# A change to a kernel

A Trainium2 kernel in raw Bass. Each change is traced through the code before it is run; then its result is given, and at the end why.

## The inputs

The reference program's inputs, by name, type and shape:

~~~text
L0_attn_inputs: float32 [32, 256, 128]
L0_attn_Wq: float32 [128, 64]
L0_attn_Wk: float32 [128, 64]
L0_attn_Wg1: float32 [128, 16]
L0_attn_Wg2: float32 [16, 64]
L0_attn_Wv: float32 [128, 128]
L0_attn_Wg: float32 [128, 128]
L0_attn_bg: float32 [128]
L0_attn_Wo: float32 [128, 128]
L0_ffn_router_w: float32 [8, 128]
L0_ffn_w1: float32 [8, 128, 256]
L0_ffn_w2: float32 [8, 256, 128]
~~~

## The kernel

This version passes the check below. Parts that the changes do not touch are left out, as marked.

~~~python
from contextlib import ExitStack
import concourse.bass as bass
from concourse import mybir
ALU = mybir.AluOpType
ACT = mybir.ActivationFunctionType
AX_X = mybir.AxisListType.X
F32 = mybir.dt.float32
F16 = mybir.dt.float16
U32 = mybir.dt.uint32
I32 = mybir.dt.int32
P = 128
TILES = 4
TOK = TILES * P
HEADS, DK, DV = 16, 4, 8
KW = HEADS * DK
SW = HEADS * DK * DV
EXPERTS = 8
FH = 2
GATE_NORM = 16.0
EPS = 1e-5
CQ, CK, CG, CV, CO, CR, CW = 0, 64, 128, 192, 320, 448, 456
PAIRS = [(a, c) for a in range(EXPERTS) for c in range(a + 1, EXPERTS)]
NC = len(PAIRS)
NT = 64
SLOTS = (NT * P + NC * (P - 1)) // P
SPARE = SLOTS - NT
REGION = NT * P + P
WORDS = 131
PA, PB, TOKEN = 128, 129, 130
RING = 10
FIRST_STEP = 3
LENT = 2
LAST_PASS_STEP = 15
GROUPS = 4
GT = NT // GROUPS
GB = GT // TILES
BACK = 4
def gla_moe_kernel(nc, x, Wq, Wk, Wg1, Wg2, Wv, Wg, bg, Wo, router_w, w1, w2, out):
    blocks = x.shape[0] * x.shape[1] // TOK
    assert blocks * TILES == NT
    slots = nc.dram_tensor("slots", [NC * REGION + SPARE * P, WORDS], F32)
    mixed = nc.dram_tensor("mixed", [NT * P, P], F32)
    xb = x.rearrange("(n s) (c p) d -> n c p s d", s=2, p=P)
    ob = out.rearrange("(n s) (c p) d -> n c p s d", s=2, p=P)
    gb = mixed.rearrange("(n s c p) d -> n c p s d", s=2, c=2, p=P)
    with ExitStack() as ctx:
        def sb(name, shape, dt=F32):
            return ctx.enter_context(nc.sbuf_tensor(name, shape, dt))
        def sem(name):
            return ctx.enter_context(nc.semaphore(name))
        def ps(name, shape=(P, 512), dt=F32):
            return ctx.enter_context(nc.psum_tensor(name, list(shape), dt))
        h_ps = [ps(f"h_ps{i}") for i in range(2)]
        y_ps = [ps(f"y_ps{i}") for i in range(2)]
        turn_ps = ps("turn_ps", (P, 1024), F16)
        state_ps = ps("state_ps")
        misc_ps = [ps(f"misc_ps{i}") for i in range(2)]
        logit_ps, route_ps = (h_ps[0], y_ps[0]), h_ps[1]
        xs = sb("xs", [P, NT, P])
        row = sb("row", [P, NT, WORDS])
        xt = [sb(f"xt{b}", [P, 2, TOK], F16) for b in range(blocks)]
        wall_hi, wall_lo = sb("wall_hi", [P, CW], F16), sb("wall_lo", [P, CW], F16)
        w1_hi = [sb(f"w1_hi{f}", [P, EXPERTS * P], F16) for f in range(FH)]
        w1_lo = [sb(f"w1_lo{f}", [P, EXPERTS * P], F16) for f in range(FH)]
        w2_sb = [sb(f"w2_sb{f}", [P, EXPERTS * P]) for f in range(FH)]
        wo = sb("wo", [P, P])
        ident, ident16 = sb("ident", [P, P]), sb("ident16", [P, P], F16)
        tri, decay_sum, same_head = sb("tri", [P, P]), sb("decay_sum", [P, P]), sb("same_head", [P, 2, P])
        ones16, late_half, early_half = sb("ones16", [P, P], F16), sb("late_half", [P, 1]), sb("early_half", [P, 1])
        bg_two, ones_two = sb("bg_two", [2, P], F16), sb("ones_two", [2, P], F16)
        minus_half = sb("minus_half", [P, GT])
        expert_at, row_at, pad_at = sb("expert_at", [1, 2 * P], I32), sb("row_at", [1, P], I32), sb("pad_at", [1, NC], I32)
        place_u = sb("place_u", [P, NT], U32)
        proj = [sb(f"proj{i}", [P, TILES, CR]) for i in range(2)]
        q_dec, k_dec = sb("q_dec", [P, TILES, KW]), sb("k_dec", [P, TILES, KW])
        kg_neg, log_g = sb("kg_neg", [P, TILES, KW]), sb("log_g", [P, TILES, KW])
        e_pos, e_neg = sb("e_pos", [P, TILES, KW]), sb("e_neg", [P, TILES, KW])
        o_var, o_r = sb("o_var", [P, TILES * HEADS]), sb("o_r", [P, TILES * HEADS])
        o_ve, o_ln = sb("o_ve", [P, TILES * HEADS]), sb("o_ln", [P, TILES * HEADS])
        span_dec, past, q_turned = sb("span_dec", [P, 1]), sb("past", [P, 2, P]), sb("q_turned", [P, P])
        kv = [sb(f"kv{i}", [P, SW]) for i in range(4)]
        gate_t = sb("gate_t", [P, TILES, P])
        with ExitStack() as early:
            def eb(name, shape, dt=F32):
                return early.enter_context(nc.sbuf_tensor(name, shape, dt))
            w1_raw = eb("w1_raw", [P, EXPERTS, 256])
            wall = eb("wall", [P, CW])
            wg1_in, wg2_in, router_in = eb("wg1_in", [P, 16]), eb("wg2_in", [16, KW]), eb("router_in", [EXPERTS, P])
            wg1_t, vmean, bg_row = eb("wg1_t", [16, P]), eb("vmean", [P, HEADS]), eb("bg_row", [1, P])
            first_half = eb("first_half", [P, P])
            bg_hi, bg_lo = eb("bg_hi", [1, P], F16), eb("bg_lo", [1, P], F16)
            pad = eb("pad", [P, WORDS])
            stats = [eb(f"stats{i}", [P, GT, 6]) for i in range(2)]
            mean_sum, mean_gap, var_sum, gap_sq, var_all, var_eps = (
                eb(n, [P, GT]) for n in ("mean_sum", "mean_gap", "var_sum", "gap_sq", "var_all", "var_eps"))
            rstd, shift = [eb(f"rstd{i}", [P, GT]) for i in range(2)], [eb(f"shift{i}", [P, GT]) for i in range(2)]
            xn = [eb(f"xn{i}", [P, TILES, P]) for i in range(4)]
            rev, code28, iota_p = eb("rev", [P, EXPERTS]), eb("code28", [P, NC]), eb("iota_p", [P, 1])
            step_a, step_b, full = eb("step_a", [P, NC]), eb("step_b", [P, NC]), eb("full", [NC, NT])
            before, upto = eb("before", [P, P], F16), eb("upto", [NC, 2 * NC], F16)
            token = eb("token", [P, NT], I32)
            logit, hit, hit_w, pick = (eb(n, [P, GT, EXPERTS]) for n in ("logit", "hit", "hit_w", "pick"))
            max1, max2, rank1, rank2, gap, gap_t, first, rank_a, rank_b, code, prod_a, share = (
                eb(n, [P, GT]) for n in ("max1", "max2", "rank1", "rank2", "gap", "gap_t", "first", "rank_a", "rank_b",
                                         "code", "prod_a", "share"))
            is_pair, upto_now = eb("is_pair", [P, GT, NC], F16), eb("upto_now", [P, GT, NC], F16)
            group, seen = eb("group", [P, GB + 1, NC], F16), eb("seen", [P, NC], F16)
            class_at, class_row, class_col = eb("class_at", [P, NC]), eb("class_row", [P, NC]), eb("class_col", [NC, 1])
            count, fills, tiles_of, tiles_row, pad_f = (
                eb("count", [NC, 1]), eb("fills", [NC, NT]), eb("tiles_of", [NC, 1]), eb("tiles_row", [NC, P], F16),
                eb("pad_f", [NC, 1]))
            group_base, place = eb("group_base", [P, GB, NC]), eb("place", [P, GT, NC])
            place_f = eb("place_f", [P, GT])
            ended, skip, took_a, took_b, took_r = (eb(n, [P, NC]) for n in ("ended", "skip", "took_a", "took_b", "took_r"))
            row_sum, expert_f = eb("row_sum", [P, 1]), eb("expert_f", [P, 3])
        slot = [sb(f"slot{i}", [P, WORDS]) for i in range(RING)]
        slot_t = [sb(f"slot_t{i}", [P, 2 * P], F16) for i in range(3)]
        h_act = [sb(f"h_act{i}", [P, 512]) for i in range(3)]
        ya = [sb(f"ya{i}", [P, P]) for i in range(2)]
        mix = [sb(f"mix{i}", [P, 2, P]) for i in range(2)]
        mix_t = [sb(f"mix_t{i}", [P, 2, P]) for i in range(2)]
        silu = [sb(f"silu{i}", [P, 2, P]) for i in range(RING // 2)]
        qs = [sb(f"qs{i}", [P, SW]) for i in range(2)]
        o, o_sq = sb("o", [P, TILES, P]), sb("o_sq", [P, TILES, P])
        o_n, go = sb("o_n", [P, TILES, P]), sb("go", [P, TILES, P])
        gate = [sb(f"gate{i}", [P, TILES, P]) for i in range(2)]
        go_t = sb("go_t", [P, TOK])
        back = [sb(f"back{i}", [P, TILES, P]) for i in range(BACK)]
        x_loaded = [sem(f"x_loaded{b}") for b in range(blocks)]
        w_small, w1_loaded, w2_loaded, pad_stored = sem("w_small"), sem("w1_loaded"), sem("w2_loaded"), sem("pad_stored")
        consts, pad_made, tokens_made, w1_high, w1_split = (
            sem("consts"), sem("pad_made"), sem("tokens_made"), sem("w1_high"), sem("w1_split"))
        wprep, wprep_pe, split_done, bg_split = sem("wprep"), sem("wprep_pe"), sem("split_done"), sem("bg_split")
        bias_ready = sem("bias_ready")
        ln_step, rstd_done, shift_done, hi_done, lo_done = (
            sem("ln_step"), sem("rstd_done"), sem("shift_done"), sem("hi_done"), sem("lo_done"))
        xn_done, stats_done = sem("xn_done"), sem("stats_done")
        xt_turned, xt_done, logits_done = sem("xt_turned"), sem("xt_done"), sem("logits_done")
        route, table, gap_done, gap_t_done = sem("route"), sem("table"), sem("gap_done"), sem("gap_t_done")
        counted, totals_done, tiles_counted, fills_summed, experts_known, experts_turned, table_done, places_done = (
            sem("counted"), sem("totals_done"), sem("tiles_counted"), sem("fills_summed"), sem("experts_known"),
            sem("experts_turned"), sem("table_done"), sem("places_done"))
        pads_known, tokens_kept = sem("pads_known"), sem("tokens_kept")
        sent = [sem(f"sent{b}") for b in range(blocks)]
        proj_done, proj_copied = sem("proj_done"), sem("proj_copied")
        kg_neg_done, kg_exp_done, kg_ln_done, log_g_done = (
            sem("kg_neg_done"), sem("kg_exp_done"), sem("kg_ln_done"), sem("log_g_done"))
        decay_done, e_done, q_done, k_done = sem("decay_done"), sem("e_done"), sem("q_done"), sem("k_done")
        kv_done, state_done = sem("kv_done"), sem("state_done")
        past_summed, past_done, q_turned_done, crossed, cross_added = (
            sem("past_summed"), sem("past_done"), sem("q_turned_done"), sem("crossed"), sem("cross_added"))
        qs_done, o_done, o_sq_done, o_var_done, o_ve_done, o_ln_done, o_r_done = (
            sem("qs_done"), sem("o_done"), sem("o_sq_done"), sem("o_var_done"), sem("o_ve_done"), sem("o_ln_done"),
            sem("o_r_done"))
        gate_t_done, gate_done, o_n_done, go_done = sem("gate_t_done"), sem("gate_done"), sem("o_n_done"), sem("go_done")
        go_turned, go_t_done, wo_done, attn_done = sem("go_turned"), sem("go_t_done"), sem("wo_done"), sem("attn_done")
        slot_loaded = [sem(f"slot_loaded{i}") for i in range(RING)]
        slot_turned, slot_t_done, up_done, gelu_done, down_done = (
            sem("slot_turned"), sem("slot_t_done"), sem("up_done"), sem("gelu_done"), sem("down_done"))
        ya_done, mix_done, mix_t_done, silu_done = sem("ya_done"), sem("mix_done"), sem("mix_t_done"), sem("silu_done")
        mixed_out = [sem(f"mixed_out{i}") for i in range(RING)]
        back_loaded, gated_back, summed, stored = (
            [sem(f"back_loaded{i}") for i in range(BACK)], [sem(f"gated_back{i}") for i in range(BACK)], sem("summed"),
            sem("stored"))
        PROJ_SLOTS = (0, 1, 4, 5)
        STATE_SLOTS = (0, 2, 3, 4)
        PAIRS_OF_SLOTS = (SLOTS + 1) // 2
        STEPS = blocks + 2
        CONSTS = 45
        def wait(eng, s, value):
            if value > 0:
                eng.wait_ge(s, value)
        def units(step, e, ahead):
            u = 8 * (step - FIRST_STEP) + e + ahead
            return u if 0 <= u < SLOTS else None
        def last_pass(step, e):
            def due(b):
                return max(8 * LAST_PASS_STEP + b // 2, 8 * (b + 3))
            return [b for b in range(blocks) if min(due(b), 8 * STEPS - 1) == 8 * step + e]
        def last_of_pair(v):
            return min(2 * v + 2, SLOTS)
        def row_hi(t):
            return row[:, t, 0:P // 2].bitcast(F16)
        def row_lo(t):
            return row[:, t, P // 2:P].bitcast(F16)
        def lent(b):
            return 1 <= b < LENT
        ROUTE = 33
        LAST_UNIT_STEP = FIRST_STEP + (SLOTS + 7) // 8
        block = ctx.enter_context(nc.Block())
        @block.sync
        def _(sp):
            def load_x(b):
                for c in range(2):
                    t = TILES * b + 2 * c
                    sp.dma_start(xs[:, t:t + 2, :], xb[b, c]).then_inc(x_loaded[b], 16)
            load_x(0)
            for dst, src in ((wall[:, CQ:CQ + KW], Wq), (wall[:, CK:CK + KW], Wk), (wall[:, CV:CV + P], Wv),
                             (wall[:, CO:CO + P], Wg), (wg1_in[:, :], Wg1), (wg2_in[:, :], Wg2),
                             (router_in[:, :], router_w), (wo[:, :], Wo),
                             (bg_row[:, :], bg.rearrange("(a n) -> a n", a=1))):
                sp.dma_start(dst, src).then_inc(w_small, 16)
            for b in range(1, blocks):
                load_x(b)
            sp.dma_start(w1_raw[:, :, :], w1.rearrange("e d f -> d e f")).then_inc(w1_loaded, 16)
            for f in range(FH):
                sp.dma_start(w2_sb[f][:, :].rearrange("p (e d) -> p e d", d=P),
                             w2[:, f * P:(f + 1) * P, :].rearrange("e p d -> p e d")).then_inc(w2_loaded, 16)
            sp.wait_ge(bg_split, 2)
            sp.dma_start(bg_two[0:1, :], bg_hi[:, :]).then_inc(bias_ready, 16)
            sp.dma_start(bg_two[1:2, :], bg_lo[:, :]).then_inc(bias_ready, 16)
            sp.wait_ge(pad_made, 2)
            for i in range(SPARE):
                sp.dma_start(slots[NC * REGION + i * P:NC * REGION + (i + 1) * P, :], pad[:, :]).then_inc(pad_stored, 16)
            sp.wait_ge(pads_known, 1)
            for c in range(NC):
                at = sp.value_load(pad_at[0:1, c:c + 1], min_val=0, max_val=NC * REGION - P)
                sp.dma_start(slots[bass.ds(at, P), :], pad[:, :]).then_inc(pad_stored, 16)
            sp.wait_ge(table_done, 1)
            sp.wait_ge(pad_stored, 16 * (SPARE + NC))
            for b in range(blocks):
                sp.wait_ge(sent[b], 16 * TILES)
            for u in range(SLOTS):
                wait(sp, mixed_out[u % RING], 16 * (u // RING))
                at = sp.value_load(row_at[0:1, u:u + 1], min_val=0, max_val=NC * REGION + (SPARE - 1) * P)
                sp.dma_start(slot[u % RING][:, :], slots[bass.ds(at, P), :]).then_inc(slot_loaded[u % RING], 16)
            for i in range(RING):
                sp.wait_ge(mixed_out[i], 16 * ((SLOTS - i + RING - 1) // RING))
            def load_back(b):
                wait(sp, summed, b - BACK + 1)
                for c in range(2):
                    sp.dma_start(back[b % BACK][:, 2 * c:2 * c + 2, :], gb[b, c]).then_inc(back_loaded[b % BACK], 16)
            def store(b):
                sp.wait_ge(summed, b + 1)
                for c in range(2):
                    t = TILES * b + 2 * c
                    sp.dma_start(ob[b, c], xs[:, t:t + 2, :]).then_inc(stored, 16)
            for b in range(blocks + BACK):
                if b >= BACK:
                    store(b - BACK)
                if b < blocks:
                    load_back(b)
            sp.wait_ge(stored, 16 * 2 * blocks)
        def outer(eng, b, i):
            if i == 0:
                wait(eng, k_done, b + 1)
                wait(eng, state_done, 4 * b)
            kk = k_dec[:, i, :].rearrange("p (h a k) -> p h a k", h=HEADS, a=1).broadcast_to([P, HEADS, DV, DK])
            vv = proj[b % 2][:, i, CV:CV + P].rearrange("p (h v a) -> p h v a", h=HEADS, a=1).broadcast_to([P, HEADS, DV, DK])
            eng.tensor_tensor(kv[i][:, :].rearrange("p (h v k) -> p h v k", h=HEADS, v=DV), kk, vv,
                              ALU.mult).then_inc(kv_done, 1)
        def key_decay(eng, b):
            wait(eng, e_done, 3 * b + 3)
            wait(eng, past_summed, b)
            wait(eng, kv_done, 4 * b)
            eng.tensor_tensor(k_dec[:, :, :], proj[b % 2][:, :, CK:CK + KW], e_neg[:, :, :], ALU.mult).then_inc(k_done, 1)
        def query_decay(eng, b):
            wait(eng, qs_done, 4 * b)
            eng.tensor_tensor(q_dec[:, :, :], proj[b % 2][:, :, CQ:CQ + KW], e_pos[:, :, :], ALU.mult).then_inc(q_done, 1)
        def gate_out(eng, m):
            wait(eng, o_n_done, m + 1)
            wait(eng, gate_done, m + 1)
            wait(eng, go_turned, m)
            eng.tensor_tensor(go[:, :, :], o_n[:, :, :], gate[m % 2][:, :, :], ALU.mult).then_inc(go_done, 1)
        def gate_back(eng, b):
            eng.wait_ge(attn_done, b + 1)
            eng.wait_ge(back_loaded[b % BACK], 16 * 2 * (b // BACK + 1))
            eng.tensor_tensor(back[b % BACK][:, :, :], back[b % BACK][:, :, :], row[:, TILES * b:TILES * b + TILES, 0:P],
                              ALU.mult).then_inc(gated_back[b % BACK], 1)
        @block.gpsimd
        def _(pool):
# ... lines 272 to 278 left out
            pool.memset(seen[:, :], 0.0).then_inc(consts, 1)
            pool.iota(class_at[:, :], [[REGION, NC]], base=-1, channel_multiplier=0,
                      allow_small_or_imprecise_dtypes=True).then_inc(consts, 1)
            pool.iota(class_col[:, :], [[0, 1]], base=0, channel_multiplier=REGION,
                      allow_small_or_imprecise_dtypes=True).then_inc(consts, 1)
            pool.iota(rev[:, :], [[-1, EXPERTS]], base=EXPERTS, channel_multiplier=0,
                      allow_small_or_imprecise_dtypes=True).then_inc(consts, 1)
            pool.iota(code28[:, :], [[1, NC]], base=1 - NC, channel_multiplier=0,
                      allow_small_or_imprecise_dtypes=True).then_inc(consts, 1)
            pool.iota(iota_p[:, :], [[0, 1]], base=0, channel_multiplier=1,
                      allow_small_or_imprecise_dtypes=True).then_inc(consts, 1)
            pool.iota(full[:, :], [[P, NT]], base=0, channel_multiplier=0,
                      allow_small_or_imprecise_dtypes=True).then_inc(consts, 1)
            made += 8
            pool.wait_ge(consts, made)
            for m, op, base_, rows, cols, n, fill in (
# ... lines 295 to 298 left out
                    (before, ALU.is_ge, -1, -1, 1, P, 0.0)):
                pool.affine_select(out=m[:, :], in_=m[:, :], compare_op=op, fill=fill, base=base_,
                                   pattern=[[cols, n]], channel_multiplier=rows).then_inc(consts, 1)
                made += 1
            for s, base_ in ((0, 0), (1, -KW)):
                m = same_head[:, s, :]
                pool.affine_select(out=m, in_=m, compare_op=ALU.is_ge, fill=0.0, base=base_,
                                   pattern=[[-DK, HEADS], [0, DV]], channel_multiplier=1).then_inc(consts, 1)
                made += 1
            for half, base_ in ((upto[:, 0:NC], 0), (upto[:, NC:2 * NC], -1)):
                pool.affine_select(out=half, in_=half, compare_op=ALU.is_ge, fill=0.0, base=base_,
                                   pattern=[[1, NC]], channel_multiplier=-1).then_inc(consts, 1)
                made += 1
            for i in range(NC - 1):
                (a0, c0), (a1, c1) = PAIRS[i], PAIRS[i + 1]
                if a1 != a0:
                    pool.memset(step_a[:, i:i + 1], float(P * (a1 - a0))).then_inc(consts, 1)
                    pool.memset(step_b[:, i:i + 1], float(P * (c1 - c0))).then_inc(consts, 1)
                    made += 2
            pool.memset(step_b[:, NC - 1:NC], 0.0).then_inc(consts, 1)
            made += 1
            pool.wait_ge(consts, made)
            for s, base_ in ((0, DK - 1), (1, KW + DK - 1)):
                m = same_head[:, s, :]
                pool.affine_select(out=m, in_=m, compare_op=ALU.is_ge, fill=0.0, base=base_,
                                   pattern=[[DK, HEADS], [0, DV]], channel_multiplier=-1).then_inc(consts, 1)
                made += 1
            assert made == CONSTS, made
            def rstd_of(g):
                wait(pool, ln_step, 6 * g + 6)
                wait(pool, xn_done, GB * (g - 1))
                pool.tensor_tensor(rstd[g % 2][:, :], var_eps[:, :], minus_half[:, :], ALU.pow).then_inc(rstd_done, 1)
            def send(g, first_tile, last_tile):
                pool.wait_ge(places_done, g + 1)
                for t in range(GT * g + first_tile, GT * g + last_tile):
                    pool.indirect_dma_start(slots[:, :], bass.IndirectOffsetOnAxis(place_u[:, t:t + 1], 0), row[:, t, :],
                                            None).then_inc(sent[t // TILES], 16)
            pool.iota(token[:, :], [[TOK, blocks], [P, 2], [2 * P, 2]], base=0, channel_multiplier=1).then_inc(tokens_made, 1)
            rstd_of(0)
            pool.wait_ge(pad_made, 1)
            pool.iota(pad[:, TOKEN:TOKEN + 1].bitcast(I32), [[0, 1]], base=NT * P, channel_multiplier=0).then_inc(pad_made, 1)
            rstd_of(1)
            send(0, 0, GT // 2)
            rstd_of(2)
            send(0, GT // 2, GT)
            send(1, 0, GT // 2)
            rstd_of(3)
            send(1, GT // 2, GT)
            for f in range(FH):
                pool.wait_ge(w1_high, f + 1)
                pool.tensor_tensor(w1_lo[f][:, :].rearrange("p (e n) -> p e n", n=P), w1_raw[:, :, f * P:(f + 1) * P],
                                   w1_hi[f][:, :].rearrange("p (e n) -> p e n", n=P), ALU.subtract).then_inc(w1_split, 1)
            send(2, 0, GT)
            key_decay(pool, 0)
            query_decay(pool, 0)
            for i in range(TILES):
                outer(pool, 0, i)
            send(3, 0, GT)
            def send_back(u):
                wait(pool, silu_done, u // 2 + 1)
                pool.indirect_dma_start(mixed[:, :], bass.IndirectOffsetOnAxis(slot[u % RING][:, TOKEN:TOKEN + 1].bitcast(U32), 0),
                                        silu[u // 2 % (RING // 2)][:, u % 2, :], None, bounds_check=NT * P - 1,
                                        oob_is_err=False).then_inc(mixed_out[u % RING], 16)
            for k in range(STEPS):
                for e in range(8):
                    u = units(k, e, -4)
                    if u is not None:
                        send_back(u)
                    if LENT <= k - 1 < blocks and e < 2:
                        outer(pool, k - 1, 2 + e)
                    if LENT <= k - 1 < blocks and e == 7:
                        gate_out(pool, k - 1)
                    if LENT <= k < blocks and e == 6:
                        key_decay(pool, k)
                        outer(pool, k, 0)
                        query_decay(pool, k)
                    if LENT <= k < blocks and e == 7:
                        outer(pool, k, 1)
                    for b in last_pass(k, e):
                        if b % 2 == 1:
                            gate_back(pool, b)
        @block.scalar
        def _(act):
            def high(b):
                wait(act, xn_done, b + 1)
                act.activation(row[:, TILES * b:TILES * b + TILES, 0:P // 2].bitcast(F16), xn[b % 4][:, :, :],
                               ACT.Copy).then_inc(hi_done, 1)
            def normal(b):
                wait(act, shift_done, b // GB + 1)
                wait(act, lo_done, b - 3)
                for j in range(TILES):
                    t = b % GB * TILES + j
                    i = act.activation(xn[b % 4][:, j, :], xs[:, TILES * b + j, :], ACT.Identity,
                                       bias=shift[b // GB % 2][:, t:t + 1], scale=rstd[b // GB % 2][:, t:t + 1])
                i.then_inc(xn_done, 1)
            def gap_tanh(g):
                act.wait_ge(gap_done, g + 1)
                wait(act, route, ROUTE * (g - 1) + 19)
                act.activation(gap_t[:, :], gap[:, :], ACT.Tanh, scale=0.5).then_inc(gap_t_done, 1)
            def keep_turned(b):
                wait(act, xt_turned, b + 1)
                act.activation(xt[b][:, :, :].rearrange("p c t -> p (c t)"), turn_ps[:, :], ACT.Copy).then_inc(xt_done, 1)
            def copy_proj(n, i):
                wait(act, proj_done, 4 * n + i + 1)
                wait(act, kv_done, 4 * (n - 2) + i + 1)
                if i == 0:
                    wait(act, gate_done, n - 1)
                    wait(act, q_done, n - 1)
                    wait(act, log_g_done, n - 1)
                act.activation(proj[n % 2][:, i, :], misc_ps[i % 2][:, 0:CR], ACT.Copy).then_inc(proj_copied, 1)
            def exponentials(m, b, n):
                act.preload_act_table_set("natural_log_exp_and_others")
                if m is not None:
                    wait(act, o_ve_done, m + 1)
                    wait(act, o_r_done, m)
                    act.activation(o_ln[:, :], o_ve[:, :], ACT.Ln).then_inc(o_ln_done, 1)
                if n is not None:
                    wait(act, kg_neg_done, n + 1)
                    wait(act, kg_ln_done, n)
                    act.activation(kg_neg[:, :, :], kg_neg[:, :, :], ACT.Exp).then_inc(kg_exp_done, 1)
                if b is not None:
                    wait(act, decay_done, b + 1)
                    wait(act, q_done, b)
# ... lines 422 to 425 left out
                    act.activation(span_dec[:, :], misc_ps[0][:, TILES * KW:TILES * KW + 1], ACT.Exp,
                                   scale=1.0 / GATE_NORM).then_inc(e_done, 1)
                if m is not None:
                    wait(act, o_ln_done, m + 1)
                    wait(act, o_n_done, m)
                    act.activation(o_r[:, :], o_ln[:, :], ACT.Exp, scale=-0.5).then_inc(o_r_done, 1)
                if n is not None:
                    wait(act, kg_exp_done, n + 1)
                    act.activation(kg_neg[:, :, :], kg_neg[:, :, :], ACT.Ln, bias=1.0).then_inc(kg_ln_done, 1)
            def gelu(u):
                wait(act, up_done, u + 1)
                wait(act, down_done, u - 2)
                act.activation(h_act[u % 3][:, :], h_ps[u % 2][:, :], ACT.Gelu).then_inc(gelu_done, 1)
            def weigh_first(u):
                wait(act, down_done, u + 1)
                wait(act, mix_done, u - 1)
                act.activation(ya[u % 2][:, :], y_ps[u % 2][:, 0:P], ACT.Copy,
                               scale=slot[u % RING][:, PA:PA + 1]).then_inc(ya_done, 1)
            def silu_tanh(v):
                wait(act, mix_done, last_of_pair(v))
                wait(act, silu_done, v - 1)
                n = last_of_pair(v) - 2 * v
                act.activation(mix_t[v % 2][:, 0:n, :], mix[v % 2][:, 0:n, :], ACT.Tanh, scale=0.5).then_inc(mix_t_done, 1)
            def turned_query(b):
                wait(act, past_summed, b + 1)
                wait(act, crossed, b)
                act.activation(q_turned[:, :], misc_ps[1][:, P:2 * P], ACT.Copy).then_inc(q_turned_done, 1)
            def step(k):
                for e in range(8):
                    if units(k, e, 0) is not None:
                        gelu(units(k, e, 0))
                    if units(k, e, -1) is not None:
                        weigh_first(units(k, e, -1))
                    u = units(k, e, -2)
                    if u is not None and (u % 2 == 1 or u == SLOTS - 1):
                        silu_tanh(u // 2)
                    if 1 <= k <= blocks and e == 0:
                        turned_query(k - 1)
                    if 1 <= k <= blocks and e == 6:
# ... lines 465 to 467 left out
                        wait(act, o_var_done, m)
                        act.activation(o_sq[:, :, :], o[:, :, :], ACT.Square).then_inc(o_sq_done, 1)
                    if 2 <= k <= blocks + 1:
                        m = k - 2
                        if e == 2:
                            wait(act, go_turned, m + 1)
                            wait(act, wo_done, m)
                            act.activation(go_t[:, :], misc_ps[0][:, :], ACT.Copy).then_inc(go_t_done, 1)
                        if e == 6:
                            wait(act, wo_done, m + 1)
# ... lines 478 to 488 left out
                    if e == 6 and k <= blocks:
                        exponentials(k - 1 if k >= 1 else None, k if k < blocks else None, k + 1 if k + 1 < blocks else None)
            for b in range(blocks + 1):
                if b < blocks:
# ... lines 493 to 505 left out
                if b == 15:
                    exponentials(None, None, 0)
            for k in range(STEPS):
                step(k)
        @block.vector
        def _(dve):
            def split_small():
                dve.wait_ge(w_small, 16 * 9)
                dve.tensor_reduce(vmean[:, :], wall[:, CV:CV + P].rearrange("p (h v) -> p h v", v=DV), AX_X,
                                  ALU.add).then_inc(wprep, 1)
                dve.tensor_scalar(wall[:, CK:CK + KW], wall[:, CK:CK + KW], DK ** -0.5, None, ALU.mult).then_inc(wprep, 1)
                dve.tensor_copy(bg_hi[:, :], bg_row[:, :]).then_inc(bg_split, 1)
                dve.wait_ge(consts, CONSTS)
# ... lines 519 to 536 left out
            def stats_of(b):
                dve.wait_ge(x_loaded[b], 16 * 2)
                for j in range(TILES):
                    i = dve.bn_stats(stats[b // GB % 2][:, b % GB * TILES + j, :], xs[:, TILES * b + j, :])
                i.then_inc(stats_done, 1)
# ... lines 542 to 556 left out
            def shift_of(g):
                wait(dve, rstd_done, g + 1)
                wait(dve, xn_done, GB * (g - 1))
                dve.scalar_tensor_tensor(out=shift[g % 2][:, :], in0=mean_sum[:, :], scalar=-0.5, in1=rstd[g % 2][:, :],
                                         op0=ALU.mult, op1=ALU.mult).then_inc(shift_done, 1)
            def low(b):
                wait(dve, hi_done, b + 1)
                dve.tensor_tensor(row[:, TILES * b:TILES * b + TILES, P // 2:P].bitcast(F16), xn[b % 4][:, :, :],
                                  row[:, TILES * b:TILES * b + TILES, 0:P // 2].bitcast(F16), ALU.subtract).then_inc(lo_done, 1)
            def negative_abs(n):
                wait(dve, proj_copied, 4 * n + 4)
                wait(dve, log_g_done, n)
                kg = proj[n % 2][:, :, CG:CG + KW]
                dve.scalar_tensor_tensor(out=kg_neg[:, :, :], in0=kg, scalar=-1.0, in1=kg, op0=ALU.mult,
                                         op1=ALU.min).then_inc(kg_neg_done, 1)
            def over(t, n):
                return t.rearrange("p (t a) -> p t a", a=1).broadcast_to([P, GT, n])
# ... lines 574 to 649 left out
            def slot_table():
# ... lines 651 to 653 left out
                dve.tensor_tensor(pad_f[:, :], count[:, :], class_col[:, :], ALU.add).then_inc(table, 1)
                dve.tensor_scalar(fills[:, :], full[:, :], count[:, 0:1], None, ALU.is_lt).then_inc(table, 1)
                dve.wait_ge(table, 3)
                dve.tensor_reduce(tiles_of[:, :], fills[:, :], AX_X, ALU.add).then_inc(table, 1)
# ... lines 658 to 660 left out
                dve.tensor_copy(pad_at[:, :], route_ps[0:1, 0:NC]).then_inc(pads_known, 1)
                dve.tensor_scalar(ended[:, :], route_ps[:, 64:64 + NC], iota_p[:, 0:1], None, ALU.is_le).then_inc(table, 1)
                dve.tensor_scalar(skip[:, :], route_ps[:, 64 + NC:64 + 2 * NC], float(P), float(REGION), ALU.mult,
                                  ALU.add).then_inc(table, 1)
                dve.wait_ge(table, 6)
# ... lines 666 to 680 left out
                dve.tensor_copy(expert_at[0:1, 0:P], route_ps[0:1, P:2 * P])
                dve.tensor_scalar(expert_at[0:1, P:2 * P], route_ps[0:1, 2 * P:3 * P], float(P), None,
                                  ALU.add).then_inc(table_done, 1)
            def log_gate(b):
                wait(dve, kg_ln_done, b + 1)
                wait(dve, decay_done, b)
                dve.scalar_tensor_tensor(out=log_g[:, :, :], in0=proj[b % 2][:, :, CG:CG + KW], scalar=0.0,
                                         in1=kg_neg[:, :, :], op0=ALU.min, op1=ALU.subtract).then_inc(log_g_done, 1)
            def past_of(b):
                wait(dve, past_summed, b + 1)
                wait(dve, q_turned_done, b + 1)
                wait(dve, e_done, 3 * b + 3)
                wait(dve, crossed, b)
                dve.scalar_tensor_tensor(out=past[:, :, :], in0=misc_ps[1][:, 0:P].rearrange("p (a d) -> p a d", a=1).broadcast_to([P, 2, P]),
                                         scalar=span_dec[:, 0:1], in1=same_head[:, :, :],
                                         op0=ALU.mult, op1=ALU.mult).then_inc(past_done, 1)
            def add_cross(b):
                wait(dve, crossed, b + 1)
                wait(dve, o_done, 4 * b + 4)
                dve.tensor_tensor(o[:, 2:TILES, :], o[:, 2:TILES, :],
                                  misc_ps[1][:, 0:2 * P].rearrange("p (s d) -> p s d", s=2), ALU.add).then_inc(cross_added, 1)
            def read_state(b, i):
                wait(dve, o_done, 4 * b + i - 1)
                wait(dve, state_done, 4 * b + i + 1)
                wait(dve, q_done, b + 1)
                qq = q_dec[:, i, :].rearrange("p (h a k) -> p h a k", h=HEADS, a=1).broadcast_to([P, HEADS, DV, DK])
                dve.tensor_tensor(qs[i % 2][:, :].rearrange("p (h v k) -> p h v k", h=HEADS, v=DV),
                                  state_ps[:, :].rearrange("p (h v k) -> p h v k", h=HEADS, v=DV), qq,
                                  ALU.mult).then_inc(qs_done, 1)
            def sum_keys(b, i):
                wait(dve, qs_done, 4 * b + i + 1)
                if i == 0:
                    wait(dve, o_n_done, b)
                dve.tensor_reduce(o[:, i, :].rearrange("p (h v) -> p h v", h=HEADS),
                                  qs[i % 2][:, :].rearrange("p (h v k) -> p h v k", h=HEADS, v=DV), AX_X,
                                  ALU.add).then_inc(o_done, 1)
            def head_var(b):
                wait(dve, o_sq_done, b + 1)
                wait(dve, o_ln_done, b)
                dve.tensor_reduce(o_var[:, :], o_sq[:, :, :].rearrange("p t (h v) -> p (t h) v", v=DV), AX_X,
                                  ALU.add).then_inc(o_var_done, 1)
                wait(dve, o_var_done, b + 1)
                dve.tensor_scalar(o_ve[:, :], o_var[:, :], 16.0 / DV, 16.0 * EPS, ALU.mult,
                                  ALU.add).then_inc(o_ve_done, 1)
            def gate_silu(b):
                wait(dve, gate_t_done, b + 1)
                wait(dve, go_done, b - 1)
                dve.scalar_tensor_tensor(out=gate[b % 2][:, :, :], in0=gate_t[:, :, :], scalar=1.0, in1=proj[b % 2][:, :, CO:CO + P],
                                         op0=ALU.add, op1=ALU.mult).then_inc(gate_done, 1)
            def gated(b):
                wait(dve, o_r_done, b + 1)
                wait(dve, go_done, b)
                dve.tensor_tensor(o_n[:, :, :].rearrange("p t (h v) -> p (t h) v", v=DV),
                                  o[:, :, :].rearrange("p t (h v) -> p (t h) v", v=DV),
                                  o_r[:, :].rearrange("p (h a) -> p h a", a=1).broadcast_to([P, TILES * HEADS, DV]),
                                  ALU.mult).then_inc(o_n_done, 1)
            def add_back(b):
                if b % 2 == 0:
                    gate_back(dve, b)
                dve.wait_ge(gated_back[b % BACK], b // BACK + 1)
                tiles = slice(TILES * b, TILES * b + TILES)
                dve.tensor_tensor(xs[:, tiles, :], xs[:, tiles, :], back[b % BACK][:, :, :], ALU.add).then_inc(summed, 1)
            def keep_slot(u):
                wait(dve, slot_turned, u + 1)
                wait(dve, up_done, u - 2)
                dve.tensor_copy(slot_t[u % 3][:, :], turn_ps[:, 0:2 * P]).then_inc(slot_t_done, 1)
            def add_second(u):
                v = u // 2
                wait(dve, ya_done, u + 1)
                wait(dve, silu_done, v - 1)
                dve.scalar_tensor_tensor(out=mix[v % 2][:, u % 2, :], in0=y_ps[u % 2][:, P:2 * P],
                                         scalar=slot[u % RING][:, PB:PB + 1], in1=ya[u % 2][:, :], op0=ALU.mult,
                                         op1=ALU.add).then_inc(mix_done, 1)
            def silu_of(v):
                wait(dve, mix_t_done, v + 1)
                n = last_of_pair(v) - 2 * v
                for u in range(2 * v, 2 * v + n):
                    wait(dve, mixed_out[u % RING], 16 * (u // RING))
                dve.scalar_tensor_tensor(out=silu[v % (RING // 2)][:, 0:n, :], in0=mix_t[v % 2][:, 0:n, :], scalar=1.0,
                                         in1=mix[v % 2][:, 0:n, :], op0=ALU.add, op1=ALU.mult).then_inc(silu_done, 1)
            dve.memset(pad[:, :], 0.0).then_inc(pad_made, 1)
            for b in range(GB):
                stats_of(b)
                if b == 1:
                    split_small()
            spread(0)
            shift_of(0)
            for b in range(blocks):
                g = b // GB
                if b % GB == 0 and g >= 1:
                    spread(g)
                    shift_of(g)
                low(b)
                if b + GB < blocks:
                    stats_of(b + GB)
                if b == 3:
                    dve.wait_ge(tokens_made, 1)
                    dve.tensor_copy(row[:, :, TOKEN:TOKEN + 1].bitcast(I32).rearrange("p t a -> p (t a)"),
                                    token[:, :]).then_inc(tokens_kept, 1)
                if b == 14:
                    negative_abs(0)
                if b % GB == 0 and g >= 1:
                    top_two(g - 1)
                if b % GB == 1 and g >= 1:
                    places(g - 1)
# ... lines 786 to 790 left out
            for k in range(STEPS):
                for e in range(8):
                    if units(k, e, 2) is not None:
                        keep_slot(units(k, e, 2))
                    if units(k, e, -1) is not None:
                        add_second(units(k, e, -1))
                    u = units(k, e, -3)
                    if u is not None and (u % 2 == 1 or u == SLOTS - 1):
                        silu_of(u // 2)
                    if 1 <= k and k + 1 < blocks and e == 6:
# ... lines 801 to 830 left out
        def _(pe):
# ... lines 832 to 837 left out
            def three(dst, a_hi, a_lo, b_hi, b_lo, stop=True):
                pe.matmul(dst, a_hi, b_hi, start=True, stop=False)
                pe.matmul(dst, a_hi, b_lo, start=False, stop=False)
                return pe.matmul(dst, a_lo, b_hi, start=False, stop=stop)
            def turn_x(b):
                wait(pe, lo_done, b + 1)
                wait(pe, xt_done, b)
                for c, part in enumerate((row_hi, row_lo)):
                    for j in range(TILES):
                        i = pe.transpose(turn_ps[:, c * TOK + j * P:c * TOK + (j + 1) * P], part(TILES * b + j), ident16[:, :])
                i.then_inc(xt_turned, 1)
            def logits(b):
                wait(pe, xt_done, b + 1)
                wait(pe, route, ROUTE * (b // GB - 2) + 6)
                for j in range(TILES):
                    c, t = slice(j * P, (j + 1) * P), TILES * b + j
                    i = three(logit_ps[b // GB % 2][:, t % GT * EXPERTS:(t % GT + 1) * EXPERTS], xt[b][:, 0, c], xt[b][:, 1, c], wall_hi[:, CR:CW],
                              wall_lo[:, CR:CW])
                i.then_inc(logits_done, 1)
            def project(n, i):
# ... lines 858 to 870 left out
                dst = misc_ps[i % 2]
                three(dst[:, 0:CR], xt[n][:, 0, c], xt[n][:, 1, c], wall_hi[:, 0:CR], wall_lo[:, 0:CR], stop=False)
                pe.matmul(dst[:, CO:CO + P], ones_two[:, :], bg_two[:, :], start=False, stop=True).then_inc(proj_done, 1)
            def count_group(g):
                wait(pe, route, ROUTE * g + 27)
                pe.matmul(route_ps[:, 0:NC], before[:, :], group[:, GB, :], start=True, stop=False)
                pe.matmul(route_ps[:, 0:NC], ones16[:, :], seen[:, :], start=False, stop=True).then_inc(counted, 1)
            def tile_table():
                pe.wait_ge(route, ROUTE * (GROUPS - 1) + 29)
                pe.matmul(route_ps[0:NC, 32:33], seen[:, :], ones16[:, 0:1], start=True, stop=True).then_inc(totals_done, 1)
                pe.wait_ge(tiles_counted, 1)
                pe.matmul(route_ps[0:1, 0:NC], pad_f[:, :], ident[0:NC, 0:NC], start=True, stop=True)
                pe.matmul(route_ps[:, 64:64 + 2 * NC], tiles_row[:, :], upto[:, :], start=True, stop=True).then_inc(fills_summed, 1)
                pe.wait_ge(experts_known, 1)
                for i in range(3):
                    m = pe.matmul(route_ps[0:1, (1 + i) * P:(2 + i) * P], expert_f[:, i:i + 1], ident[:, :], start=True, stop=True)
                m.then_inc(experts_turned, 1)
            def states(b, i):
                wait(pe, kv_done, 4 * b + i + 1)
                wait(pe, qs_done, 4 * b + i)
                pe.matmul(state_ps[:, :], tri[:, :], kv[i][:, :], start=True, stop=True).then_inc(state_done, 1)
            def decay(b):
# ... lines 893 to 899 left out
                for s in range(2):
                    dst = misc_ps[0][s * KW:(s + 1) * KW, TILES * KW:TILES * KW + 1]
                    pe.matmul(dst, log_g[:, s, :], late_half[:, :], start=True, stop=False)
                    i = pe.matmul(dst, log_g[:, 2 + s, :], early_half[:, :], start=False, stop=True)
                i.then_inc(decay_done, 1)
            def past_sums(b):
                wait(pe, k_done, b + 1)
                wait(pe, q_done, b + 1)
                if b >= 2:
                    wait(pe, attn_done, b - 1)
                elif b + 1 < blocks:
                    wait(pe, proj_copied, 4 * (b + 1) + 4)
                for s in range(2):
                    pe.matmul(misc_ps[1][s * KW:(s + 1) * KW, 0:P], k_dec[:, s, :], proj[b % 2][:, s, CV:CV + P],
                              start=True, stop=True)
                pe.transpose(misc_ps[1][:, P:2 * P], q_dec[:, 2:TILES, :].rearrange("p t k -> p (t k)"), ident[:, :]).then_inc(past_summed, 1)
            def cross(b):
                wait(pe, past_done, b + 1)
                wait(pe, q_turned_done, b + 1)
                if b + 2 < blocks:
                    wait(pe, proj_copied, 4 * (b + 2) + 2)
                pe.matmul(misc_ps[1][:, 0:2 * P], q_turned[:, :], past[:, :, :].rearrange("p s d -> p (s d)"), start=True,
                          stop=True).then_inc(crossed, 1)
            def turn_slot(u):
                wait(pe, slot_loaded[u % RING], 16 * (u // RING + 1))
                wait(pe, slot_t_done, u)
                for c in range(2):
                    i = pe.transpose(turn_ps[:, c * P:(c + 1) * P], slot[u % RING][:, c * P // 2:(c + 1) * P // 2].bitcast(F16),
                                     ident16[:, :])
                i.then_inc(slot_turned, 1)
            experts = {}
            def read_experts(u):
                experts[u] = [pe.value_load(expert_at[0:1, i * P + u:i * P + u + 1], min_val=0, max_val=P * (EXPERTS - 1))
                              for i in range(2)]
            def up(u):
                wait(pe, slot_t_done, u + 1)
                wait(pe, gelu_done, u - 1)
                xh, xl = slot_t[u % 3][:, 0:P], slot_t[u % 3][:, P:2 * P]
                for i in range(2):
                    for f in range(FH):
                        w = bass.ds(experts[u][i], P)
                        dst = h_ps[u % 2][:, (2 * i + f) * P:(2 * i + f + 1) * P]
                        pe.matmul(dst, w1_hi[f][:, w], xh, start=True, stop=False)
                        pe.matmul(dst, w1_hi[f][:, w], xl, start=False, stop=False)
                        m = pe.matmul(dst, w1_lo[f][:, w], xh, start=False, stop=True)
                m.then_inc(up_done, 1)
            def down(u):
                wait(pe, gelu_done, u + 1)
                wait(pe, mix_done, u - 1)
                for i in range(2):
                    for f in range(FH):
                        m = pe.matmul(y_ps[u % 2][:, i * P:(i + 1) * P], h_act[u % 3][:, (2 * i + f) * P:(2 * i + f + 1) * P],
                                      w2_sb[f][:, bass.ds(experts[u][i], P)], start=(f == 0), stop=(f == FH - 1))
                m.then_inc(down_done, 1)
            def step(k):
                for e in range(8):
                    if k == FIRST_STEP - 1 and e == 6:
                        pe.wait_ge(table_done, 1)
                        pe.wait_ge(w1_split, 2)
                        pe.wait_ge(w2_loaded, 16 * FH)
                    if units(k, e, 2) is not None:
                        turn_slot(units(k, e, 2))
                        read_experts(units(k, e, 2))
                    if units(k, e, 0) is not None:
                        up(units(k, e, 0))
                    if units(k, e, -1) is not None:
                        down(units(k, e, -1))
                    if 1 <= k <= blocks and e == 0:
# ... lines 968 to 974 left out
                    if 2 <= k <= blocks + 1:
                        m = k - 2
                        if e == 2:
# ... lines 978 to 983 left out
                            for j in range(TILES):
                                i = pe.transpose(misc_ps[0][:, j * P:(j + 1) * P], go[:, j, :], ident[:, :])
                            i.then_inc(go_turned, 1)
                        if e == 6:
# ... lines 988 to 1017 left out
_INS = ['L0_attn_inputs', 'L0_attn_Wq', 'L0_attn_Wk', 'L0_attn_Wg1', 'L0_attn_Wg2', 'L0_attn_Wv', 'L0_attn_Wg',
        'L0_attn_bg', 'L0_attn_Wo', 'L0_ffn_router_w', 'L0_ffn_w1', 'L0_ffn_w2']
_OUTS = [((32, 256, 128), 'float32')]
def kernel(**inputs):
# ... lines 1022 to 1027 left out
    for name in _INS:
        a = _np.ascontiguousarray(inputs[name])
        arrays[f"in_{name}_dram"] = a
        args.append(nc.dram_tensor(f"in_{name}_dram", a.shape, _mybir.dt.from_np(a.dtype), kind="ExternalInput").ap())
    for i, (shape, dtype) in enumerate(_OUTS):
        dt = _mybir.dt.from_np(_np.dtype(dtype))
        args.append(nc.dram_tensor(f"out_{i}_dram", shape, dt, kind="ExternalOutput").ap())
# ... lines 1035 to 1039 left out
~~~

## The check

Each version is built for the chip and then run in the instruction-level simulator with its race detector on. The run must end, and the outputs must be finite and agree with the reference within bounds. A version can fail by a data race, a semaphore race, a deadlock, NaN or inf, wrong values, a read of memory that it has not written, or a refusal by the build. The simulator fills memory that was never written with NaN and refuses most reads of bytes that still belong to an earlier tile. The race detector takes semaphore waits and drains, with what follows from them, as order. Queue order serves between TensorE's matmuls and transposes, except in the row-tile case below; on another engine it does not order a compute instruction's write after an earlier compute instruction's read, whatever the distance. It also counts as data races, when nothing orders them, two engines on one PSUM bank and 32-partition quadrant, reads included; two matmuls from different row tiles of one tiling mode into one bank and quadrant; and two Pool instructions in which different Q7 cores both read or both write the same 16 partitions, the cores being counted from each operand's start partition. A wait on an engine's compute instruction covers its earlier compute instructions. Most reads of SBUF or PSUM bytes last written under another tensor's name are refused, padding included.

## Change 1, to the kernel above

~~~diff
--- before.py
+++ after.py
@@ -28,6 +28,7 @@
 WORDS = 131
 PA, PB, TOKEN = 128, 129, 130
 RING = 10
+PADS = NC + RING + 4
 FIRST_STEP = 3
 LENT = 2
 LAST_PASS_STEP = 15
@@ -39,10 +40,10 @@
     blocks = x.shape[0] * x.shape[1] // TOK
     assert blocks * TILES == NT
     slots = nc.dram_tensor("slots", [NC * REGION + SPARE * P, WORDS], F32)
-    mixed = nc.dram_tensor("mixed", [NT * P, P], F32)
+    mixed = nc.dram_tensor("mixed", [NT * P + PADS * P, P], F32)
     xb = x.rearrange("(n s) (c p) d -> n c p s d", s=2, p=P)
     ob = out.rearrange("(n s) (c p) d -> n c p s d", s=2, p=P)
-    gb = mixed.rearrange("(n s c p) d -> n c p s d", s=2, c=2, p=P)
+    gb = mixed[0:NT * P, :].rearrange("(n s c p) d -> n c p s d", s=2, c=2, p=P)
     with ExitStack() as ctx:
         def sb(name, shape, dt=F32):
             return ctx.enter_context(nc.sbuf_tensor(name, shape, dt))
@@ -89,7 +90,7 @@
             wg1_t, vmean, bg_row = eb("wg1_t", [16, P]), eb("vmean", [P, HEADS]), eb("bg_row", [1, P])
             first_half = eb("first_half", [P, P])
             bg_hi, bg_lo = eb("bg_hi", [1, P], F16), eb("bg_lo", [1, P], F16)
-            pad = eb("pad", [P, WORDS])
+            pad = eb("pad", [P, PADS, WORDS])
             stats = [eb(f"stats{i}", [P, GT, 6]) for i in range(2)]
             mean_sum, mean_gap, var_sum, gap_sq, var_all, var_eps = (
                 eb(n, [P, GT]) for n in ("mean_sum", "mean_gap", "var_sum", "gap_sq", "var_all", "var_eps"))
@@ -211,11 +212,11 @@
             sp.dma_start(bg_two[1:2, :], bg_lo[:, :]).then_inc(bias_ready, 16)
             sp.wait_ge(pad_made, 2)
             for i in range(SPARE):
-                sp.dma_start(slots[NC * REGION + i * P:NC * REGION + (i + 1) * P, :], pad[:, :]).then_inc(pad_stored, 16)
+                sp.dma_start(slots[NC * REGION + i * P:NC * REGION + (i + 1) * P, :], pad[:, NC + i % (PADS - NC), :]).then_inc(pad_stored, 16)
             sp.wait_ge(pads_known, 1)
             for c in range(NC):
                 at = sp.value_load(pad_at[0:1, c:c + 1], min_val=0, max_val=NC * REGION - P)
-                sp.dma_start(slots[bass.ds(at, P), :], pad[:, :]).then_inc(pad_stored, 16)
+                sp.dma_start(slots[bass.ds(at, P), :], pad[:, c, :]).then_inc(pad_stored, 16)
             sp.wait_ge(table_done, 1)
             sp.wait_ge(pad_stored, 16 * (SPARE + NC))
             for b in range(blocks):
@@ -336,7 +337,8 @@
             pool.iota(token[:, :], [[TOK, blocks], [P, 2], [2 * P, 2]], base=0, channel_multiplier=1).then_inc(tokens_made, 1)
             rstd_of(0)
             pool.wait_ge(pad_made, 1)
-            pool.iota(pad[:, TOKEN:TOKEN + 1].bitcast(I32), [[0, 1]], base=NT * P, channel_multiplier=0).then_inc(pad_made, 1)
+            pool.iota(pad[:, :, TOKEN:TOKEN + 1].bitcast(I32).rearrange("p j a -> p (j a)"), [[P, PADS]], base=NT * P,
+                      channel_multiplier=1).then_inc(pad_made, 1)
             rstd_of(1)
             send(0, 0, GT // 2)
             rstd_of(2)
@@ -357,8 +359,7 @@
             def send_back(u):
                 wait(pool, silu_done, u // 2 + 1)
                 pool.indirect_dma_start(mixed[:, :], bass.IndirectOffsetOnAxis(slot[u % RING][:, TOKEN:TOKEN + 1].bitcast(U32), 0),
-                                        silu[u // 2 % (RING // 2)][:, u % 2, :], None, bounds_check=NT * P - 1,
-                                        oob_is_err=False).then_inc(mixed_out[u % RING], 16)
+                                        silu[u // 2 % (RING // 2)][:, u % 2, :], None).then_inc(mixed_out[u % RING], 16)
             for k in range(STEPS):
                 for e in range(8):
                     u = units(k, e, -4)
@@ -758,7 +759,7 @@
                     wait(dve, mixed_out[u % RING], 16 * (u // RING))
                 dve.scalar_tensor_tensor(out=silu[v % (RING // 2)][:, 0:n, :], in0=mix_t[v % 2][:, 0:n, :], scalar=1.0,
                                          in1=mix[v % 2][:, 0:n, :], op0=ALU.add, op1=ALU.mult).then_inc(silu_done, 1)
-            dve.memset(pad[:, :], 0.0).then_inc(pad_made, 1)
+            dve.memset(pad[:, :, :], 0.0).then_inc(pad_made, 1)
             for b in range(GB):
                 stats_of(b)
                 if b == 1:
~~~

### Trace

1. The hunks in order.
- `PADS = NC + RING + 4` is 28 + 10 + 4 = 42.
- `mixed` grows from 8192 rows to 8192 + 42·128 = 13568 rows, and `gb` views only rows 0 to 8191.
- `pad` in the `early` stack goes from `[P, WORDS]` to `[P, PADS, WORDS]`, 524 B to 22008 B per partition.
- The spare stores read `pad[:, NC + i % 14, :]` and the class stores read `pad[:, c, :]`. Both still increment `pad_stored`.
- The Pool iota writes a token in every pad row with `channel_multiplier=1`.
- `send_back` loses `bounds_check` and `oob_is_err`.
- The DVE memset covers the whole pad.

2. Token values. The iota gives 8192 + 128·j + p. For j=0, p=0 it is 8192; for j=20, p=5 it is 10757; for j=41, p=127 it is 13567. `mixed` has 13568 rows, so the last index is in range without a bounds check. Real tokens stay within 0 to 8191. The output of the iota is a strided int32 SBUF view of 42 elements, which GpSimd can write. `pad_made` still reaches 2, memset first and iota after `pool.wait_ge(pad_made, 1)`. SP waits for 2, so all 42 groups are written before any store.

3. Can two rows of one scatter, or two scatters in flight, hit one row of `mixed`? SLOTS = (8192 + 28·127)//128 = 11748//128 = 91, and SPARE = 27. Spare i uses group 28 + i%14, so i=0 and i=14 share tokens 11776 to 11903. Those units lie 14 apart. `silu_of` waits `wait(dve, mixed_out[u % RING], 16 * (u // RING))`, so unit u waits for unit u-10, and unit u-4 had waited for unit u-14. That chain orders them. Within one scatter p makes the rows distinct. Class tokens use groups 0 to 27, one group per class, and a class has at most one partly filled tile. `load_back` reads only the first 8192 rows, after SP's waits on all `mixed_out`. This suspicion closes.

4. Does it fit? The permanent tensors come to:
- `xs` 32768, `row` 33536, `xt` 32768, `wall_hi/lo` 1824, w1 halves 8192, `w2_sb` 8192, `wo` 512: 117792.
- Identities 768, `tri` with `decay_sum` and `same_head` 2048, `ones16` and halves 264, bias pair 512, `minus_half` 64, the `_at` rows 1648, `place_u` 256: 123352.
- `proj` 14336, q/k/kg/log/e 6144, `o_var` and kin 1024, `span_dec`/`past`/`q_turned` 1540, `kv` 8192, `gate_t` 2048: 156636.

The early tensors are 12960 before `pad`, 22008 for it, and about 19430 after it, in all about 54400. The sum is about 211030 B. The Trainium skill's SBUF page gives about 208 KiB usable, 212992 B. Rounding each small tensor to 32 B adds roughly 520 B, giving about 211550. It fits with about 1.4 KB left.

5. The early stack closes before `slot` is allocated, so later tensors lie over the early ones. Which tensors now lie over `pad`? In bytes from the early base, `pad` covers about 12960 to 34970. The later tensors are: `slot` 0 to 5240, `slot_t` to 6776, `h_act` to 12920, `ya` to 13944, `mix` to 15992, `mix_t` to 18040, `silu` to 23160, `qs` to 27256, `o` to 29304, `o_sq` to 31352, `o_n` to 33400, `go` to 35448. Rounding moves these by about 200 B. In the passing version `pad` ended near 13484, under the end of `h_act` and `ya` only. Now it also lies under `qs`, `o`, `o_sq`, `o_n` and most of `go`.

6. Who still reads `pad` then? SP's 27 spare stores and 28 class stores. The bytes of `qs` correspond to groups (23160 − 12960)/524 ≈ 19 to 27, read by class stores c = 19 to 27. Those stores are issued after `sp.wait_ge(pads_known, 1)`, which DVE increments inside `slot_table`. The bytes of `o` and `o_sq` correspond to groups 27 to 35, also read by spare stores.

7. What tells another engine that those reads are finished? The stores increment `pad_stored`, and the only printed wait is `sp.wait_ge(pad_stored, 16 * (SPARE + NC))`. After it SP loads slots and increments `slot_loaded`. The first waiter for that is PE's `turn_slot(0)`: `units(k, e, 2)` is 8(k−3)+e+2, zero at k=2, e=6. DVE's `keep_slot(0)` is also at k=2, e=6. This protects `h_act`, `ya`, `mix`, `mix_t` and `silu`, all written from the unit pipeline after the first slot.

8. Is the first write of `qs` after that point? `qs` is written by DVE in `read_state(0, i)`, waiting on `o_done`, `state_done` and `q_done`. None of these comes from SP's pad stores: `kv` for block 0 comes from Pool's `outer(pool, 0, i)`, `q_done` from `query_decay(pool, 0)`, and states from PE. The exact calls in DVE's `step` body are left out, so their place is taken from the other engines. ACT's `exponentials(k - 1, ...)` at k=1, e=6 waits `o_ve_done` 1, so block 0 must have been through `qs`. PE at k=2, e=2 transposes `go[:, j, :]` for m = 0, which needs `o_n`, `o_r`, and therefore `qs` and `o` of block 0. That is earlier in PE's program than `turn_slot(0)` at k=2, e=6. Hence the writes of `qs`, `o`, `o_sq`, `o_n` and `go` for block 0 precede the first wait that carries `pad_stored`.

9. Could another printed wait supply the order? `table_done`, `w1_split` and `w2_loaded` do not follow from the pad stores. `sent[b]` comes from Pool's scatters of `row`. `pads_known` shows only that the address exists, before the DMA is issued. The Trainium skill's DMA page says that only the full completion count shows a DMA to be finished. Parts of `slot_table` and lines 786 to 790 are left out. A DVE wait on `pad_stored` there is not shown, the old layout did not need one, and the diff adds none.

10. Other shifted overlays: `gate` now falls over stats, `rstd`, `shift` and `xn[0]`. Their reads are covered by `xn_done`, `hi_done` and `lo_done` before DVE reaches the steps. `back` is loaded only after all the `mixed_out` waits. No second fault shows here.

11. Weighing. Indices, token uniqueness and space close. The larger `pad` places DMA sources under the attention scratch. DVE's first `qs` write has no printed order after SP's class stores of groups 19 to 27. In simulated time the stores may well finish first, so values can stay right, but the race detector goes by semaphores. The forecast is a data race between the stores from `pad` and the write of `qs` (or `o`). The remaining doubt is a wait in the left-out DVE lines.

Verdict before the run: it fails with a data race (chance of passing: 20 in 100).

### Result

The version failed with a data race.

~~~text
RaceCondition: Single-core race (core 0)
WRITE(o) without proper synchronization with prior op READ(pad) that updates pad_stored to 240, but this WRITE only waited on pad_stored >= 0. The prior op is SDMA packets on HWDGE queue of SP (qSPDynamicHW) engines 0,1,2,3,4,5,6,7,8,9,10,11,12,13,14,15 (#60 on engine 0).
Prior Instruction I-114 :  SP DMACopy out=[dt.float32@slots_set+30752512:[[131, 128], [1, 131]]] in=[dt.float32@pad_set+3668:[[5502, 128], [1, 131]]] queue=qSPDynamicHW mode=Copy oob_is_err=True cce_op=AluOpType.bypass single_packet=False ant_dge_precooked=True  update:S[pad_stored]+=16
Current Instruction I-5006 : DVE TensorReduce wait:S[qs_done]>=1 out=[dt.float32@o_set:[[512, 128], [1, 128]]] in=[dt.float32@qs0_set:[[512, 128], [4, 128], [1, 4]]] op=AluOpType.add axis=AxisListType.X  update:S[o_done]++1
~~~

## Trying a fix

Steps 5 to 8 found it. Offset 3668 is 28·131, and 240 is 16·15: spare store i=14 reads `pad` group 28, under `o` written by `sum_keys`. DVE needs the full `pad_stored` count before its first `qs` write, which also covers class stores and later scratch.

~~~diff
--- before.py
+++ after.py
@@ -702,4 +702,6 @@
                                   misc_ps[1][:, 0:2 * P].rearrange("p (s d) -> p s d", s=2), ALU.add).then_inc(cross_added, 1)
             def read_state(b, i):
+                if b == 0 and i == 0:
+                    dve.wait_ge(pad_stored, 16 * (SPARE + NC))
                 wait(dve, o_done, 4 * b + i - 1)
                 wait(dve, state_done, 4 * b + i + 1)
~~~

The wait for 880 comes before block 0 writes `qs`, and `o`, `o_sq`, `o_n` and `go` follow from it. No bytes are added. The risk is a deadlock if the left-out call of `slot_table` comes after `read_state(0, 0)`; that is unlikely, since the old layout put `full`, which `slot_table` reads, under `qs0`. A shifted overlay such as `gate` over `stats` or `xn` could still hide a second race. Chance of passing: 84 in 100.

The patched version passed the check.

The run confirms that DVE's wait for `pad_stored` closes the reported race and builds no deadlock; the patched version was not run on a chip. It does not show which later writes needed the wait. The calls of `read_state` and `slot_table` are left out, but the pass bears out their order: the count of 880 includes the class stores, which SP issues only after `pads_known` from `slot_table`. The patch cures the fault, giving up overlap of block 0's state reads with the pad stores. The same wait before DVE's `for k in range(STEPS):` would be another place only if `slot_table` has run by then, which the printed lines do not show; otherwise it would deadlock.

## Why change 1 failed

The deciding rule is the Trainium skill's DMA page: only the full completion count shows a DMA finished. Before the change `pad` lay under `ya` and perhaps the end of `h_act`, both written after slot loads that SP issues behind its own full wait.

The chip has no order either, so harm is possible there. The reported store likely finishes in time. Class stores come later, and a spoiled token would steer the scatter whose `bounds_check` was removed.

The trace in hindsight. Steps 5 to 8 decided it and hold: the overlay in bytes, then the absence of a `pad_stored` path before block 0's attention writes. Step 11 put class stores of groups 19 to 27 against `qs` first, with `o` only in brackets; the message names `o` and a spare store, the pairing step 6 listed. The runs do not show whether the `qs` pair races.

Steps 8, 9 and 11 rested on left-out DVE lines; the message's `pad_stored >= 0` settles that this write had no such wait. Step 3's "Those units lie 14 apart" rests on left-out `slot_table` lines, and step 4's 520 B rounding is a guess; the patched version keeps the token scheme and the same tensors, which supports both in simulation.

To carry over. When a tensor in a released stack grows, recompute which later tensors fall on its bytes. For each one, find what orders every earlier access to those bytes, DMA reads included, before the new writes.
